# A change to a kernel

A Trainium2 kernel in raw Bass. Each change is traced through the code before it is run; then its result is given, and at the end why.

## The inputs

From the reference program:

~~~python
kernel_name = 'mk_dlrm_tower_d1_rec_r8_2b71e3'
~~~

The reference program's inputs, by name, type and shape:

~~~text
r_dense_features: float32 [2048, 128]
ids: int32 [2048, 26]
tbl_0: float32 [1000, 128]
tbl_1: float32 [1000, 128]
tbl_2: float32 [125000, 128]
tbl_3: float32 [1250, 128]
tbl_4: float32 [1000, 128]
tbl_5: float32 [12500, 128]
tbl_6: float32 [12500, 128]
tbl_7: float32 [12500, 128]
tbl_8: float32 [1000, 128]
tbl_9: float32 [1000, 128]
tbl_10: float32 [1000, 128]
tbl_11: float32 [12500, 128]
tbl_12: float32 [1000, 128]
tbl_13: float32 [1250, 128]
tbl_14: float32 [12500, 128]
tbl_15: float32 [12500, 128]
tbl_16: float32 [1000, 128]
tbl_17: float32 [1250, 128]
tbl_18: float32 [12500, 128]
tbl_19: float32 [1000, 128]
tbl_20: float32 [12500, 128]
tbl_21: float32 [1000, 128]
tbl_22: float32 [12500, 128]
tbl_23: float32 [1250, 128]
tbl_24: float32 [1000, 128]
tbl_25: float32 [1000, 128]
W_top1: float32 [607, 512]
b_top1: float32 [512]
W_top2: float32 [512, 256]
b_top2: float32 [256]
W_top3: float32 [256, 1]
~~~

## The kernel

This version passes the check below.

~~~python
import concourse.bass as bass
from concourse import mybir
from concourse.alu_op_type import AluOpType as ALU
from contextlib import ExitStack
B, F, D = 2048, 26, 128
ROWS = [1000, 1000, 125000, 1250, 1000, 12500, 12500, 12500, 1000, 1000, 1000, 12500, 1000,
        1250, 12500, 12500, 1000, 1250, 12500, 1000, 12500, 1000, 12500, 1250, 1000, 1000]
N1, N2 = 512, 256
P = 128
NF = F + 1
SMALL = min(ROWS)
LOOKUPS = (10, 9)
NO = max(LOOKUPS)
ONEHOT = [f for f in range(F) if ROWS[f] == SMALL][:NO]
GATHERED = [[f for f in range(F) if f not in ONEHOT[:k]] for k in LOOKUPS]
CH = 256
TILES = CH // P
NCH = B // CH
Q = 4
NI = NF
QS = CH // Q
PACK = 2
TILE = P // (Q // PACK)
UNITS = -(-max(len(fs) for fs in GATHERED) // 2)
NR = 2 * UNITS - 1
def units(fs):
    pairs = len(fs) - UNITS
    return [fs[2 * u:2 * u + 2] for u in range(pairs)] + [[f] for f in fs[2 * pairs:]]
UNIT = [units(fs) for fs in GATHERED]
RPP = 8
TP = SMALL // RPP
GPU = 8
GUNITS = QS // GPU
NJ = NF - 1
PAIRS = NF * (NF - 1) // 2
DIST = NF // 2
ZC = -(-PAIRS // P)
ZR = PAIRS // ZC
ZI = ZR // DIST
EARLY = 5
IDS = [[(0, 1), (1, EARLY), (EARLY, k)] for k in LOOKUPS]
LAYER2, LAYER3 = 4, 5
START = ("i0 s0 s1 i1 s2 l0 s3 l1 r0 i2 s4 l2 s5 l3 r1 s6 l4 s7 l5 r2 s8 l6 s9 l7 r3 j0 l8 j1 l9 r4 f "
         "n0 r5 n1 n2 r6 n3 n4 r7 j2 r8")
SLOT1 = "d0 j0 d1 l5 d2 d3 r0 l6 d4 d5 l7 d6 d7 r1 j1 l8 r2 f n0 n1 r3 n2 r4 n3 r5 n4 r6 r7 j2 r8"
SLOT = ["m0 j0 m1 r0 m2 m3 r1 m4 d0 d1 m5 d2 d3 l5 r2 d4 d5 l6 d6 d7 l7 r3 j1 l8 l9 r4 f n0 n1 r5 n2 r6 n3 j2 r7 n4 r8",
        "m0 j0 m1 r0 m2 m3 r1 m4 d0 d1 m5 d2 d3 l5 r2 d4 d5 l6 d6 d7 l7 r3 j1 l8 r4 f n0 n1 r5 n2 r6 n3 j2 r7 n4 r8"]
SLOT_LAST = "m0 m1 r0 m2 m3 r1 m4 d0 d1 m5 d2 d3 l5 r2 d4 d5 l6 d6 d7 l7 r3 l8 r4 f r5 r6 r7 r8"
DOTS = "d0 d1 d2 d3 d4 d5 d6 d7"
MLP = "m0 m1 m2 m3 m4 m5"
WEIGHT_DMAS = ZC + 6
DMA = 16
def steps(order):
    return [(step[0], int(step[1:] or 0)) for step in order.split()]
def before(h, par):
    return sum(LOOKUPS) * h + sum(LOOKUPS[:par])
def following(h, par):
    return (h, 1) if par == 0 else (h + 1, 0)
def pair(row):
    i, d = divmod(row, DIST)
    if i == NF - 1:
        return NJ - DIST + d, NF - 1
    i, j = divmod(i * (NJ + 1) + d + 1, NJ)
    return min(i, j), max(i, j)
assert sorted(pair(row) for row in range(PAIRS)) == [(a, b) for a in range(NF) for b in range(a + 1, NF)]
Z_DMAS = ZC + 2
def dlrm_tower(nc, dense_t, dense_f, idx, ids_t, tables, w1, b1, w2, b2, w3, y):
    fp32, fp32r, i32, i16 = mybir.dt.float32, mybir.dt.float32r, mybir.dt.int32, mybir.dt.int16
    ACT = mybir.ActivationFunctionType
    dots_dram = nc.dram_tensor("dots_scratch", (2, NI * (NJ + 1), CH), fp32, kind="Internal").ap()
    ctx = ExitStack()
    with ctx:
        def sb(name, shape, dt):
            return ctx.enter_context(nc.sbuf_tensor(name, shape, dt))
        def ps(name, shape, dt):
            return ctx.enter_context(nc.psum_tensor(name, shape, dt))
        def sem(name):
            return ctx.enter_context(nc.semaphore(name))
        feat = sb("feat", [P, 2, CH, NF], fp32)
        table_hi = sb("table_hi", [P, NO, RPP * D], fp32r)
        table_lo = sb("table_lo", [P, NO, RPP * D], fp32r)
        onehot = sb("onehot", [P, 2, RPP, CH], fp32r)
        ids_bc = sb("ids_bc", [P, NO, CH], i16)
        rows = sb("rows", [P, NR, TILES, D], fp32)
        dense_sb = sb("dense_sb", [P, CH], fp32)
        idx_sb = sb("idx_sb", [P, 2, NR * TILES], i32)
        dots = sb("dots", [P, PACK * NJ * QS], fp32)
        zt = sb("zt", [P, ZC + 1, CH], fp32)
        w1_sb = sb("w1_sb", [P, ZC + 1, N1], fp32)
        w2_sb = sb("w2_sb", [P, N1 // P, N2], fp32)
        w3_sb = sb("w3_sb", [P, N2 // P], fp32)
        b1_sb = sb("b1_sb", [P, N1 // P], fp32)
        b2_sb = sb("b2_sb", [P, N2 // P], fp32)
        h1 = sb("h1", [P, N1 // P, CH], fp32)
        y_sb = sb("y_sb", [P, B // P], fp32)
        row_i = sb("row_i", [P, 1], i32)
        row_f = sb("row_f", [P, 1], fp32)
        ident = sb("ident", [P, P], fp32)
        diag = h1[:, 2, 0:P].bitcast(i32)
        w1_dense2 = h1[:, 0:2, :].rearrange("p a b -> p (a b)")
        def raw_table(u):
            if u == NO - 1:
                return zt[:].rearrange("p c b -> p (c b)")
            home, slot = (dots[:], u) if u < 3 else (feat[:, 1].rearrange("p b f -> p (b f)"), u - 3)
            return home[:, slot * RPP * D:(slot + 1) * RPP * D]
        tr_ps = ps("tr_ps", [P, 2, CH], fp32)
        oh_ps = ps("oh_ps", [P, 2, 512], fp32)
        dot_ps = ps("dot_ps", [P, 2, 512], fp32)
        mlp_ps = ps("mlp_ps", [P, 2, 512], fp32)
        def z_of(h, par):
            if chunk(h, par) == NCH - 1:
                spare = feat[:, 0].rearrange("p b f -> p (b f)")[:, 0:(ZC + 1) * CH]
                return spare.rearrange("p (c b) -> p c b", b=CH)
            return zt[:]
        def h2_half(h, par, x):
            return z_of(h, par)[:, x, :]
        def lookup_place(u):
            return u % 2
        def lookup_back(par, u):
            return 1 if par == 0 and u == 0 else 2
        def lookup_psum(u):
            return oh_ps[:, lookup_place(u), 0:CH]
        idx_loaded = [sem(f"idx_loaded{p}") for p in range(2)]
        ids_loaded = [sem(f"ids_loaded{j}") for j in range(len(IDS[0]))]
        rows_loaded = [sem(f"rows_loaded{u}") for u in range(UNITS)]
        dense_loaded = sem("dense_loaded")
        table_loaded = [sem(f"table_loaded{u}") for u in range(NO)]
        dense_out = sem("dense_out")
        weights_loaded = sem("weights_loaded")
        slot_free = sem("slot_free")
        iotas_made = sem("iotas_made")
        ids_shifted = sem("ids_shifted")
        row_f_made = sem("row_f_made")
        ident_made = sem("ident_made")
        hi_made = sem("hi_made")
        lo_made = sem("lo_made")
        w1_summed = sem("w1_summed")
        onehot_made = sem("onehot_made")
        transposed = sem("transposed")
        transposed_out = sem("transposed_out")
        looked_up = sem("looked_up")
        looked_up_out = sem("looked_up_out")
        dots_done = sem("dots_done")
        dots_out_act = sem("dots_out_act")
        dots_out_dve = sem("dots_out_dve")
        dots_stored = sem("dots_stored")
        z_loaded = sem("z_loaded")
        last_z_loaded = sem("last_z_loaded")
        l1_done = sem("l1_done")
        h1_made = sem("h1_made")
        l2_done = sem("l2_done")
        h2_made = sem("h2_made")
        l3_done = sem("l3_done")
        y_made = sem("y_made")
        y_stored = sem("y_stored")
        def chunk(h, par):
            return 2 * h + par
        def feat_view(par, f0, nf, step):
            v = feat[:, par].rearrange("p b f -> p f b")
            return v[:, f0:f0 + step * (nf - 1) + 1:step]
        def dots_of(h, par):
            if isinstance(h, int) and chunk(h, par) == NCH - 1:
                return rows[:].rearrange("p f t d -> p (f t d)")[:, 0:PACK * NJ * QS]
            return dots[:]
        def dot_rows(t):
            return slice(TILE * t, TILE * t + PACK * NI)
        def dot_copy(h, par, v, t):
            dst = dots_of(h, par)[dot_rows(t)].rearrange("p (x g) -> p x g", g=QS)[:, :, v * GPU:(v + 1) * GPU]
            src = dot_ps[dot_rows(t), v % 2, 0:GPU * PACK * NJ].rearrange("p (g x) -> p x g", g=GPU)
            return dst, src
        block = ctx.enter_context(nc.Block())
        @block.sync
        def _(sp):
            def load_idx(h, par):
                sp.dma_start(idx_sb[:, par, :], idx[bass.ds(chunk(h, par), 1)].rearrange("a p x -> (a p) x")
                             ).then_inc(idx_loaded[par], DMA)
            def load_ids(h, par, j):
                a, b = IDS[par][j]
                src = ids_t[bass.ds(chunk(h, par), 1), a:b, :].rearrange("a f b -> a (f b)")
                sp.dma_start(ids_bc[:, a:b, :].rearrange("p f b -> p (f b)"),
                             src.broadcast_to([P, (b - a) * CH])).then_inc(ids_loaded[j], DMA)
            def load_dense(h, par):
                sp.dma_start(dense_sb[:], dense_f[bass.ds(chunk(h, par), 1)].rearrange("a p b -> (a p) b")
                             ).then_inc(dense_loaded, DMA)
            def load_table(u):
                raw = raw_table(u)
                src = tables[ONEHOT[u]].rearrange("(r c) d -> r (c d)", c=RPP)
                sp.dma_start(raw[0:120], src[0:120]).then_inc(table_loaded[u], DMA)
                sp.dma_start(raw[120:TP], src[120:TP]).then_inc(table_loaded[u], DMA)
            def next_dense(h, par):
                sp.wait_ge(dense_out, chunk(h, par) + 1)
                load_dense(*following(h, par))
            def late_ids(h, par):
                sp.wait_ge(onehot_made, before(h, par) + LOOKUPS[par])
                load_ids(*following(h, par), 2)
            def next_ids(h, par):
                late_ids(h, par)
                for j in range(2):
                    sp.wait_ge(onehot_made, before(*following(h, par)) + IDS[1 - par][j][1])
                    load_ids(h + 1, par, j)
            def next_idx(h, par):
                sp.wait_ge(transposed, (chunk(h, par) + 1) * UNITS)
                load_idx(h + 1, par)
            def make_z(h, par):
                n = chunk(h, par)
                z = z_of(h, par)
                loaded = z_loaded if n < NCH - 1 else last_z_loaded
                sp.wait_ge(dots_out_act, GUNITS * (n + 1))
                sp.wait_ge(dots_out_dve, GUNITS * (n + 1))
                products = dots_dram[par, 0:NI * NJ, :].rearrange("(i j) b -> i j b", j=NJ)
                for q in range(Q):
                    row = TILE * (q // PACK) + NI * (q % PACK)
                    own = dots_of(h, par)[row:row + NI].rearrange("p (k j g) -> p k j g", k=PACK, j=NJ)
                    sp.dma_start(products[:, :, q * QS:(q + 1) * QS], own[:, q % PACK]).then_inc(dots_stored, DMA)
                if 0 < n < NCH - 1:
                    sp.wait_ge(l3_done, n)
                sp.dma_start(z[:, ZC, :], dense_t[bass.ds(n, 1)].rearrange("a p b -> (a p) b")
                             ).then_inc(loaded, DMA)
                sp.wait_ge(dots_stored, Q * DMA * (n + 1))
                for c in range(ZC):
                    i0, m = c * ZI, min(ZI, NF - 1 - c * ZI)
                    runs = dots_dram[par, i0 * (NJ + 1) + 1:(i0 + m) * (NJ + 1) + 1, :]
                    sp.dma_start(z[0:m * DIST, c, :],
                                 runs.rearrange("(i d) b -> i d b", d=NJ + 1)[:, 0:DIST, :]
                                 ).then_inc(loaded, DMA)
                sp.dma_start(z[ZR - DIST:ZR, ZC - 1, :], dots_dram[par, NI * NJ - DIST:NI * NJ, :]
                             ).then_inc(loaded, DMA)
            load_idx(0, 0)
            load_ids(0, 0, 0)
            load_table(0)
            load_table(1)
            load_ids(0, 0, 1)
            for u in range(2, 5):
                load_table(u)
            load_ids(0, 0, 2)
            for u in range(5, NO):
                load_table(u)
            load_dense(0, 0)
            load_idx(0, 1)
            for j in range(2):
                sp.wait_ge(onehot_made, IDS[0][j][1])
                load_ids(0, 1, j)
            next_dense(0, 0)
            next_ids(0, 0)
            next_idx(0, 0)
            for c in range(ZC):
                sp.dma_start(w1_sb[0:ZR, c, :], w1[D + c * ZR:D + (c + 1) * ZR, :]).then_inc(weights_loaded, DMA)
            sp.dma_start(w1_sb[:, ZC, :], w1[0:D, :]).then_inc(weights_loaded, DMA)
            sp.wait_ge(ident_made, 1)
            sp.dma_start(w1_dense2, w1[D + PAIRS:, :]).then_inc(weights_loaded, DMA)
            sp.dma_start(w2_sb[:], w2.rearrange("(c p) n -> p c n", p=P)).then_inc(weights_loaded, DMA)
            sp.dma_start(w3_sb[:], w3).then_inc(weights_loaded, DMA)
            sp.dma_start(b1_sb[:], b1).then_inc(weights_loaded, DMA)
            sp.dma_start(b2_sb[:], b2).then_inc(weights_loaded, DMA)
            make_z(0, 0)
            next_dense(0, 1)
            next_ids(0, 1)
            next_idx(0, 1)
            for h in range(1, NCH // 2 - 1):
                make_z(h - 1, 1)
                next_dense(h, 0)
                next_ids(h, 0)
                next_idx(h, 0)
                make_z(h, 0)
                next_dense(h, 1)
                next_ids(h, 1)
                next_idx(h, 1)
            last = NCH // 2 - 1
            make_z(last - 1, 1)
            next_dense(last, 0)
            late_ids(last, 0)
            make_z(last, 0)
            make_z(last, 1)
            sp.wait_ge(y_made, NCH)
            sp.dma_start(y, y_sb[:]).then_inc(y_stored, DMA)
            sp.wait_ge(y_stored, DMA)
        @block.gpsimd
        def _(pool):
            nc.gpsimd.iota(row_i[:], [[1, 1]], base=0, channel_multiplier=-RPP)
            nc.gpsimd.iota(diag, [[1, P]], base=0, channel_multiplier=-1).then_inc(iotas_made, 1)
            def gathers(h, par):
                pool.wait_ge(idx_loaded[par], DMA * (h + 1))
                pool.sem_inc(slot_free, 1)
                for u in range(UNITS):
                    if not (isinstance(h, int) and h == 0 and par == 0):
                        pool.wait_ge(transposed, (chunk(h, par) - 1) * UNITS + u + 1)
                        pool.sem_inc(slot_free, 1)
                    for k in range(len(UNIT[par][u])):
                        g = 2 * u + k
                        for t in range(TILES):
                            nc.gpsimd.indirect_dma_start(
                                rows[:, g, t, :], None, tables[UNIT[par][u][k]],
                                bass.IndirectOffsetOnAxis(
                                    ap=idx_sb[:, par, g * TILES + t:g * TILES + t + 1], axis=0),
                            ).then_inc(rows_loaded[u], DMA)
            gathers(0, 0)
            gathers(0, 1)
            for h in range(1, NCH // 2):
                gathers(h, 0)
                gathers(h, 1)
        @block.scalar
        def _(act):
            def split_hi(u):
                act.wait_ge(table_loaded[u], 2 * DMA)
                nc.scalar.activation(table_hi[0:TP, u, :], raw_table(u)[0:TP], ACT.Copy).then_inc(hi_made, 1)
            def shift_ids(h, par, j):
                a, b = IDS[par][j]
                if isinstance(h, int) and h == 0 and par == 0 and j == 0:
                    act.wait_ge(row_f_made, 1)
                act.wait_ge(ids_loaded[j], DMA * (chunk(h, par) + 1))
                nc.scalar.activation(ids_bc[:, a:b, :], ids_bc[:, a:b, :], ACT.Identity,
                                     bias=row_f[:, 0:1]).then_inc(ids_shifted, 1)
            def dense_to_feat(h, par):
                act.wait_ge(dense_loaded, DMA * (chunk(h, par) + 1))
                nc.scalar.activation(feat_view(par, 0, 1, 1)[:, 0], dense_sb[:], ACT.Copy).then_inc(dense_out, 1)
            def transposed_to_feat(h, par, u):
                act.wait_ge(transposed, chunk(h, par) * UNITS + u + 1)
                fs = UNIT[par][u]
                m, step = len(fs), fs[-1] - fs[0]
                nc.scalar.activation(feat_view(par, fs[0] + 1, m, max(step, 1)),
                                     tr_ps[:, 0:m], ACT.Copy).then_inc(transposed_out, 1)
            def looked_up_to_feat(h, par, u):
                act.wait_ge(looked_up, before(h, par) + u + 1)
                nc.scalar.activation(feat_view(par, ONEHOT[u] + 1, 1, 1)[:, 0], lookup_psum(u),
                                     ACT.Copy).then_inc(looked_up_out, 1)
            def dots_to_sbuf(h, par, v):
                n = chunk(h, par)
                act.wait_ge(dots_done, n * GUNITS + v + 1)
                if v == 0 and not (isinstance(n, int) and n in (0, NCH - 1)):
                    act.wait_ge(dots_stored, Q * DMA * n)
                nc.scalar.activation(*dot_copy(h, par, v, 0), ACT.Copy).then_inc(dots_out_act, 1)
            def relu1(h, par, x):
                if isinstance(h, int) and h == 0 and par == 0 and x == 0:
                    act.wait_ge(weights_loaded, WEIGHT_DMAS * DMA)
                    act.wait_ge(w1_summed, 1)
                act.wait_ge(l1_done, chunk(h, par) * (N1 // P) + x + 1)
                nc.scalar.activation(h1[:, x, :], mlp_ps[:, x % 2, 0:CH], ACT.Relu,
                                     bias=b1_sb[:, x:x + 1]).then_inc(h1_made, 1)
            def relu2(h, par, x):
                act.wait_ge(l2_done, chunk(h, par) * (N2 // P) + x + 1)
                nc.scalar.activation(h2_half(h, par, x), mlp_ps[:, x, 0:CH], ACT.Relu,
                                     bias=b2_sb[:, x:x + 1]).then_inc(h2_made, 1)
            def output(h, par):
                n = chunk(h, par)
                act.wait_ge(l3_done, n + 1)
                nc.scalar.activation(y_sb[:, bass.ds(n * TILES, TILES)], mlp_ps[:, 0, 0:TILES],
                                     ACT.Copy).then_inc(y_made, 1)
            def mlp_step(h, par, step):
                if step < LAYER2:
                    relu1(h, par, step)
                if step == LAYER2:
                    for x in range(N2 // P):
                        relu2(h, par, x)
                if step == LAYER3:
                    output(h, par)
            def run(order, rows=None, done=None, after=None, old=None):
                for kind, x in steps(order):
                    if kind == "i":
                        shift_ids(*rows, x)
                    if kind == "j":
                        shift_ids(*after, x)
                    if kind == "d":
                        dots_to_sbuf(*done, x)
                    if kind == "r":
                        transposed_to_feat(*rows, x)
                    if kind == "f":
                        dense_to_feat(*rows)
                    if kind == "l":
                        looked_up_to_feat(*rows, x)
                    if kind == "n":
                        looked_up_to_feat(*after, x)
                    if kind == "s":
                        split_hi(x)
                    if kind == "m":
                        mlp_step(*old, x)
            act.wait_ge(iotas_made, 1)
            nc.scalar.activation(row_f[:], row_i[:], ACT.Copy).then_inc(row_f_made, 1)
            run(START, rows=(0, 0), after=(0, 1))
            run(SLOT1, rows=(0, 1), done=(0, 0), after=(1, 0))
            for h in range(1, NCH // 2):
                run(SLOT[0], rows=(h, 0), done=(h - 1, 1), after=(h, 1), old=(h - 1, 0))
                if h < NCH // 2 - 1:
                    run(SLOT[1], rows=(h, 1), done=(h, 0), after=(h + 1, 0), old=(h - 1, 1))
            last = NCH // 2 - 1
            run(SLOT_LAST, rows=(last, 1), done=(last, 0), old=(last - 1, 1))
            run(DOTS, done=(last, 1))
            run(MLP, old=(last, 0))
            run(MLP, old=(last, 1))
        @block.vector
        def _(dve):
            dve.wait_ge(iotas_made, 1)
            nc.vector.tensor_scalar(ident[:], diag, 0.0, None, ALU.is_equal).then_inc(ident_made, 1)
            def split_lo(u):
                dve.wait_ge(hi_made, u + 1)
                nc.vector.tensor_tensor(table_lo[0:TP, u, :], raw_table(u)[0:TP],
                                        table_hi[0:TP, u, :].bitcast(fp32), ALU.subtract).then_inc(lo_made, 1)
            def make_onehot(h, par, u):
                starts = [a for a, b in IDS[par]]
                if u in starts:
                    dve.wait_ge(ids_shifted, chunk(h, par) * len(IDS[0]) + starts.index(u) + 1)
                if not (isinstance(h, int) and h == 0 and par == 0 and u < 2):
                    dve.wait_ge(looked_up, before(h, par) + u + 1 - lookup_back(par, u))
                for c in range(RPP):
                    last = nc.vector.tensor_scalar(onehot[0:TP, lookup_place(u), c, :],
                                                   ids_bc[0:TP, u, :], float(c), None, ALU.is_equal)
                last.then_inc(onehot_made, 1)
            def dots_to_sbuf(h, par, v):
                n = chunk(h, par)
                dve.wait_ge(dots_done, n * GUNITS + v + 1)
                if v == 0 and not (isinstance(n, int) and n in (0, NCH - 1)):
                    dve.wait_ge(dots_stored, Q * DMA * n)
                nc.vector.tensor_copy(*dot_copy(h, par, v, 1)).then_inc(dots_out_dve, 1)
            def slot(dot, cur=None, after=None):
                late = range(EARLY, LOOKUPS[cur[1]]) if cur else ()
                for u in late[:2]:
                    make_onehot(*cur, u)
                for v in range(GUNITS):
                    dots_to_sbuf(*dot, v)
                    if v in (3, 5, 7) and EARLY + v // 2 + 1 in late:
                        make_onehot(*cur, EARLY + v // 2 + 1)
                if isinstance(dot[0], int) and dot == (0, 0):
                    dve.wait_ge(weights_loaded, WEIGHT_DMAS * DMA)
                    nc.vector.tensor_tensor(w1_sb[:, ZC, :], w1_sb[:, ZC, :], w1_dense2,
                                            ALU.add).then_inc(w1_summed, 1)
                if after:
                    for u in range(EARLY):
                        make_onehot(*after, u)
            for u in range(LOOKUPS[0]):
                make_onehot(0, 0, u)
                split_lo(u)
            for u in range(EARLY):
                make_onehot(0, 1, u)
            slot(dot=(0, 0), cur=(0, 1), after=(1, 0))
            for h in range(1, NCH // 2 - 1):
                slot(dot=(h - 1, 1), cur=(h, 0), after=(h, 1))
                slot(dot=(h, 0), cur=(h, 1), after=(h + 1, 0))
            last = NCH // 2 - 1
            slot(dot=(last - 1, 1), cur=(last, 0), after=(last, 1))
            slot(dot=(last, 0), cur=(last, 1))
            slot(dot=(last, 1))
        @block.tensor
        def _(pe):
            def is_first(h, par, u=0):
                return isinstance(h, int) and h == 0 and par == 0 and u == 0
            def transposes(h, par, u):
                loads = [DMA * TILES * len(UNIT[p][u]) for p in range(2)]
                pe.wait_ge(rows_loaded[u], sum(loads) * h + sum(loads[:par + 1]))
                if is_first(h, par, u):
                    pe.wait_ge(ident_made, 1)
                else:
                    pe.wait_ge(transposed_out, chunk(h, par) * UNITS + u)
                for k in range(len(UNIT[par][u])):
                    for t in range(TILES):
                        last = nc.tensor.transpose(tr_ps[:, k, t * P:(t + 1) * P], rows[:, 2 * u + k, t, :], ident[:])
                last.then_inc(transposed, 1)
            def lookup(h, par, u):
                m = before(h, par) + u
                new_table = isinstance(h, int) and h == 0 and par == 0
                if new_table:
                    pe.wait_ge(hi_made, u + 1)
                pe.wait_ge(onehot_made, m + 1)
                if not (isinstance(m, int) and m < 2):
                    pe.wait_ge(looked_up_out, m + 1 - lookup_back(par, u))
                for part in (table_hi, table_lo):
                    if part is table_lo and new_table:
                        pe.wait_ge(lo_made, u + 1)
                    for c in range(RPP):
                        last = nc.tensor.matmul(lookup_psum(u), part[0:TP, u, c * D:(c + 1) * D],
                                                onehot[0:TP, lookup_place(u), c, :],
                                                start=(part is table_hi and c == 0),
                                                stop=(part is table_lo and c == RPP - 1))
                last.then_inc(looked_up, 1)
            def dot_products(h, par, v):
                n = chunk(h, par)
                if v == 0:
                    pe.wait_ge(transposed_out, UNITS * (n + 1))
                    pe.wait_ge(looked_up_out, before(h, par) + LOOKUPS[par])
                    pe.wait_ge(dense_out, n + 1)
                if not (isinstance(n, int) and n == 0 and v < 2):
                    pe.wait_ge(dots_out_act, n * GUNITS + v - 1)
                    pe.wait_ge(dots_out_dve, n * GUNITS + v - 1)
                for gi in range(GPU):
                    for t in range(Q // PACK):
                        b0 = Q * (v * GPU + gi) + PACK * t
                        batches = feat[:, par, b0:b0 + PACK, :]
                        last = nc.tensor.matmul(dot_ps[dot_rows(t), v % 2, gi * PACK * NJ:(gi + 1) * PACK * NJ],
                                                batches.rearrange("p q f -> p (q f)"),
                                                batches[:, :, 0:NJ],
                                                start=True, stop=True)
                last.then_inc(dots_done, 1)
            def layer1(h, par, x):
                n = chunk(h, par)
                first = isinstance(n, int) and n == 0
                if x == 0:
                    if n < NCH - 1:
                        pe.wait_ge(z_loaded, DMA * Z_DMAS * (n + 1))
                    else:
                        pe.wait_ge(last_z_loaded, DMA * Z_DMAS)
                    if first:
                        pe.wait_ge(weights_loaded, WEIGHT_DMAS * DMA)
                        pe.wait_ge(w1_summed, 1)
                    else:
                        pe.wait_ge(y_made, n)
                if x == 1 and not first:
                    pe.wait_ge(h2_made, n * (N2 // P))
                if x >= 2:
                    pe.wait_ge(h1_made, n * (N1 // P) + x - 1)
                for c in range(ZC + 1):
                    m = ZR if c < ZC else P
                    last = nc.tensor.matmul(mlp_ps[:, x % 2, 0:CH], w1_sb[0:m, c, x * P:(x + 1) * P],
                                            z_of(h, par)[0:m, c, :], start=(c == 0), stop=(c == ZC))
                last.then_inc(l1_done, 1)
            def layer2(h, par):
                n = chunk(h, par)
                for x in range(N2 // P):
                    for c in range(N1 // P):
                        if x == 0 and c in (0, N1 // P - 1):
                            pe.wait_ge(h1_made, (N1 // P) * (n + 1) - (c == 0))
                        last = nc.tensor.matmul(mlp_ps[:, x, 0:CH], w2_sb[:, c, x * P:(x + 1) * P],
                                                h1[:, c, :], start=(c == 0), stop=(c == N1 // P - 1))
                    last.then_inc(l2_done, 1)
            def layer3(h, par):
                pe.wait_ge(h2_made, (N2 // P) * (chunk(h, par) + 1))
                for t in range(TILES):
                    for c in range(N2 // P):
                        last = nc.tensor.matmul(mlp_ps[:, 0, t:t + 1], h2_half(h, par, c)[:, t * P:(t + 1) * P],
                                                w3_sb[:, c:c + 1], start=(c == 0), stop=(c == N2 // P - 1))
                last.then_inc(l3_done, 1)
            def mlp_step(h, par, step):
                if step < LAYER2:
                    layer1(h, par, step)
                if step == LAYER2:
                    layer2(h, par)
                if step == LAYER3:
                    layer3(h, par)
            def run(order, rows=None, done=None, after=None, old=None):
                for kind, x in steps(order):
                    if kind == "d":
                        dot_products(*done, x)
                    if kind == "r":
                        transposes(*rows, x)
                    if kind == "l":
                        lookup(*rows, x)
                    if kind == "n":
                        lookup(*after, x)
                    if kind == "m":
                        mlp_step(*old, x)
            run(START, rows=(0, 0), after=(0, 1))
            run(SLOT1, rows=(0, 1), done=(0, 0), after=(1, 0))
            for h in range(1, NCH // 2):
                run(SLOT[0], rows=(h, 0), done=(h - 1, 1), after=(h, 1), old=(h - 1, 0))
                if h < NCH // 2 - 1:
                    run(SLOT[1], rows=(h, 1), done=(h, 0), after=(h + 1, 0), old=(h - 1, 1))
            last = NCH // 2 - 1
            run(SLOT_LAST, rows=(last, 1), done=(last, 0), old=(last - 1, 1))
            run(DOTS, done=(last, 1))
            run(MLP, old=(last, 0))
            run(MLP, old=(last, 1))
def kernel(**inputs):
    import numpy as np
    import concourse.bacc as bacc
    from concourse.bass_utils import run_bass_kernel_spmd
    nc = bacc.Bacc("TRN2", target_bir_lowering=False, num_devices=1)
    ids = np.ascontiguousarray(inputs["ids"])
    dense = np.asarray(inputs["r_dense_features"])
    ids16 = ids.view(np.int16).reshape(B, F, -1)[:, :, 0]
    def grouped(a):
        return a.reshape(Q, QS, -1).transpose(1, 0, 2).reshape(CH, -1)
    idx = np.zeros((NCH, P, NR, TILES), ids.dtype)
    for n in range(NCH):
        for u, fs in enumerate(UNIT[n % 2]):
            unit_ids = grouped(ids[n * CH:(n + 1) * CH, fs]).reshape(TILES, P, len(fs))
            idx[n, :, 2 * u:2 * u + len(fs)] = unit_ids.transpose(1, 2, 0)
    place = {ab: row for row, ab in enumerate((a, b) for a in range(NF) for b in range(a + 1, NF))}
    order = np.r_[0:D, [D + place[pair(row)] for row in range(PAIRS)], D + PAIRS:2 * D + PAIRS]
    arrays = {
        "dense_t": dense.reshape(NCH, CH, D).transpose(0, 2, 1),
        "idx": idx.reshape(NCH, P, NR * TILES),
        "dense_f": np.stack([grouped(dense[n * CH:(n + 1) * CH]).T for n in range(NCH)]),
        "ids_t": np.stack([grouped(ids16[n * CH:(n + 1) * CH, ONEHOT]).T for n in range(NCH)]),
    }
    for f in range(F):
        arrays[f"tbl_{f}"] = inputs[f"tbl_{f}"]
    arrays["W_top1"], arrays["W_top2"] = np.asarray(inputs["W_top1"])[order], inputs["W_top2"]
    for name in ("b_top1", "b_top2", "W_top3"):
        arrays[name] = np.asarray(inputs[name]).reshape(-1, P).T
    arrays = {name: np.ascontiguousarray(a) for name, a in arrays.items()}
    aps = {name: nc.dram_tensor(name + "_dram", a.shape, mybir.dt.from_np(a.dtype), kind="ExternalInput").ap()
           for name, a in arrays.items()}
    y = nc.dram_tensor("y_dram", (P, B // P), mybir.dt.float32, kind="ExternalOutput").ap()
    dlrm_tower(nc, aps["dense_t"], aps["dense_f"], aps["idx"], aps["ids_t"], [aps[f"tbl_{f}"] for f in range(F)],
               aps["W_top1"], aps["b_top1"], aps["W_top2"], aps["b_top2"], aps["W_top3"], y)
    r = run_bass_kernel_spmd(nc, [{name + "_dram": a for name, a in arrays.items()}], core_ids=[0])
    return r.results[0]["y_dram"].T.reshape(B, 1)
~~~

## The check

Each version is built for the chip and then run in the instruction-level simulator with its race detector on. The run must end, and the outputs must be finite and agree with the reference within bounds. A version can fail by a data race, a semaphore race, a deadlock, NaN or inf, wrong values, a read of memory that it has not written, or a refusal by the build. The simulator fills memory that was never written with NaN and refuses most reads of bytes that still belong to an earlier tile.

## Change 1, to the kernel above

~~~diff
--- before.py
+++ after.py
@@ -39,15 +39,17 @@
 ZI = ZR // DIST
 EARLY = 5
 IDS = [[(0, 1), (1, EARLY), (EARLY, k)] for k in LOOKUPS]
-LAYER2, LAYER3 = 4, 5
+LAYER2 = 4
+HALF = RPP // 2
+HALVES = 3
 START = ("i0 s0 s1 i1 s2 l0 s3 l1 r0 i2 s4 l2 s5 l3 r1 s6 l4 s7 l5 r2 s8 l6 s9 l7 r3 j0 l8 j1 l9 r4 f "
          "n0 r5 n1 n2 r6 n3 n4 r7 j2 r8")
 SLOT1 = "d0 j0 d1 l5 d2 d3 r0 l6 d4 d5 l7 d6 d7 r1 j1 l8 r2 f n0 n1 r3 n2 r4 n3 r5 n4 r6 r7 j2 r8"
-SLOT = ["m0 j0 m1 r0 m2 m3 r1 m4 d0 d1 m5 d2 d3 l5 r2 d4 d5 l6 d6 d7 l7 r3 j1 l8 l9 r4 f n0 n1 r5 n2 r6 n3 j2 r7 n4 r8",
-        "m0 j0 m1 r0 m2 m3 r1 m4 d0 d1 m5 d2 d3 l5 r2 d4 d5 l6 d6 d7 l7 r3 j1 l8 r4 f n0 n1 r5 n2 r6 n3 j2 r7 n4 r8"]
-SLOT_LAST = "m0 m1 r0 m2 m3 r1 m4 d0 d1 m5 d2 d3 l5 r2 d4 d5 l6 d6 d7 l7 r3 l8 r4 f r5 r6 r7 r8"
+SLOT = ["m0 j0 m1 r0 m2 m3 r1 m4 d0 d1 d2 d3 l5 r2 d4 d5 l6 d6 d7 l7 r3 j1 l8 l9 r4 f n0 n1 r5 n2 r6 n3 j2 r7 n4 r8",
+        "m0 j0 m1 r0 m2 m3 r1 m4 d0 d1 d2 d3 l5 r2 d4 d5 l6 d6 d7 l7 r3 j1 l8 r4 f n0 n1 r5 n2 r6 n3 j2 r7 n4 r8"]
+SLOT_LAST = "m0 m1 r0 m2 m3 r1 m4 d0 d1 d2 d3 l5 r2 d4 d5 l6 d6 d7 l7 r3 l8 r4 f r5 r6 r7 r8"
 DOTS = "d0 d1 d2 d3 d4 d5 d6 d7"
-MLP = "m0 m1 m2 m3 m4 m5"
+MLP = "m0 m1 m2 m3 m4"
 WEIGHT_DMAS = ZC + 6
 DMA = 16
 def steps(order):
@@ -79,7 +81,7 @@
         feat = sb("feat", [P, 2, CH, NF], fp32)
         table_hi = sb("table_hi", [P, NO, RPP * D], fp32r)
         table_lo = sb("table_lo", [P, NO, RPP * D], fp32r)
-        onehot = sb("onehot", [P, 2, RPP, CH], fp32r)
+        onehot = sb("onehot", [P, HALVES, HALF, CH], fp32r)
         ids_bc = sb("ids_bc", [P, NO, CH], i16)
         rows = sb("rows", [P, NR, TILES, D], fp32)
         dense_sb = sb("dense_sb", [P, CH], fp32)
@@ -88,9 +90,10 @@
         zt = sb("zt", [P, ZC + 1, CH], fp32)
         w1_sb = sb("w1_sb", [P, ZC + 1, N1], fp32)
         w2_sb = sb("w2_sb", [P, N1 // P, N2], fp32)
-        w3_sb = sb("w3_sb", [P, N2 // P], fp32)
+        w3_sb = sb("w3_sb", [P, N2], fp32)
         b1_sb = sb("b1_sb", [P, N1 // P], fp32)
-        b2_sb = sb("b2_sb", [P, N2 // P], fp32)
+        b2_sb = sb("b2_sb", [P, N2], fp32)
+        h2 = sb("h2", [P, TILES, N2], fp32)
         h1 = sb("h1", [P, N1 // P, CH], fp32)
         y_sb = sb("y_sb", [P, B // P], fp32)
         row_i = sb("row_i", [P, 1], i32)
@@ -112,12 +115,12 @@
                 spare = feat[:, 0].rearrange("p b f -> p (b f)")[:, 0:(ZC + 1) * CH]
                 return spare.rearrange("p (c b) -> p c b", b=CH)
             return zt[:]
-        def h2_half(h, par, x):
-            return z_of(h, par)[:, x, :]
         def lookup_place(u):
             return u % 2
         def lookup_back(par, u):
             return 1 if par == 0 and u == 0 else 2
+        def onehot_half(m, half):
+            return onehot[0:TP, (2 * m + half) % HALVES]
         def lookup_psum(u):
             return oh_ps[:, lookup_place(u), 0:CH]
         idx_loaded = [sem(f"idx_loaded{p}") for p in range(2)]
@@ -136,9 +139,9 @@
         lo_made = sem("lo_made")
         w1_summed = sem("w1_summed")
         onehot_made = sem("onehot_made")
+        onehot_read = sem("onehot_read")
         transposed = sem("transposed")
         transposed_out = sem("transposed_out")
-        looked_up = sem("looked_up")
         looked_up_out = sem("looked_up_out")
         dots_done = sem("dots_done")
         dots_out_act = sem("dots_out_act")
@@ -150,7 +153,6 @@
         h1_made = sem("h1_made")
         l2_done = sem("l2_done")
         h2_made = sem("h2_made")
-        l3_done = sem("l3_done")
         y_made = sem("y_made")
         y_stored = sem("y_stored")
         def chunk(h, par):
@@ -191,12 +193,12 @@
                 sp.wait_ge(dense_out, chunk(h, par) + 1)
                 load_dense(*following(h, par))
             def late_ids(h, par):
-                sp.wait_ge(onehot_made, before(h, par) + LOOKUPS[par])
+                sp.wait_ge(onehot_made, 2 * (before(h, par) + LOOKUPS[par]))
                 load_ids(*following(h, par), 2)
             def next_ids(h, par):
                 late_ids(h, par)
                 for j in range(2):
-                    sp.wait_ge(onehot_made, before(*following(h, par)) + IDS[1 - par][j][1])
+                    sp.wait_ge(onehot_made, 2 * (before(*following(h, par)) + IDS[1 - par][j][1]))
                     load_ids(h + 1, par, j)
             def next_idx(h, par):
                 sp.wait_ge(transposed, (chunk(h, par) + 1) * UNITS)
@@ -213,7 +215,7 @@
                     own = dots_of(h, par)[row:row + NI].rearrange("p (k j g) -> p k j g", k=PACK, j=NJ)
                     sp.dma_start(products[:, :, q * QS:(q + 1) * QS], own[:, q % PACK]).then_inc(dots_stored, DMA)
                 if 0 < n < NCH - 1:
-                    sp.wait_ge(l3_done, n)
+                    sp.wait_ge(l1_done, N1 // P * n)
                 sp.dma_start(z[:, ZC, :], dense_t[bass.ds(n, 1)].rearrange("a p b -> (a p) b")
                              ).then_inc(loaded, DMA)
                 sp.wait_ge(dots_stored, Q * DMA * (n + 1))
@@ -238,7 +240,7 @@
             load_dense(0, 0)
             load_idx(0, 1)
             for j in range(2):
-                sp.wait_ge(onehot_made, IDS[0][j][1])
+                sp.wait_ge(onehot_made, 2 * IDS[0][j][1])
                 load_ids(0, 1, j)
             next_dense(0, 0)
             next_ids(0, 0)
@@ -249,9 +251,9 @@
             sp.wait_ge(ident_made, 1)
             sp.dma_start(w1_dense2, w1[D + PAIRS:, :]).then_inc(weights_loaded, DMA)
             sp.dma_start(w2_sb[:], w2.rearrange("(c p) n -> p c n", p=P)).then_inc(weights_loaded, DMA)
-            sp.dma_start(w3_sb[:], w3).then_inc(weights_loaded, DMA)
+            sp.dma_start(w3_sb[:], w3.broadcast_to([P, N2])).then_inc(weights_loaded, DMA)
             sp.dma_start(b1_sb[:], b1).then_inc(weights_loaded, DMA)
-            sp.dma_start(b2_sb[:], b2).then_inc(weights_loaded, DMA)
+            sp.dma_start(b2_sb[:], b2.broadcast_to([P, N2])).then_inc(weights_loaded, DMA)
             make_z(0, 0)
             next_dense(0, 1)
             next_ids(0, 1)
@@ -271,7 +273,7 @@
             late_ids(last, 0)
             make_z(last, 0)
             make_z(last, 1)
-            sp.wait_ge(y_made, NCH)
+            sp.wait_ge(y_made, TILES * NCH)
             sp.dma_start(y, y_sb[:]).then_inc(y_stored, DMA)
             sp.wait_ge(y_stored, DMA)
         @block.gpsimd
@@ -320,7 +322,7 @@
                 nc.scalar.activation(feat_view(par, fs[0] + 1, m, max(step, 1)),
                                      tr_ps[:, 0:m], ACT.Copy).then_inc(transposed_out, 1)
             def looked_up_to_feat(h, par, u):
-                act.wait_ge(looked_up, before(h, par) + u + 1)
+                act.wait_ge(onehot_read, 2 * (before(h, par) + u + 1))
                 nc.scalar.activation(feat_view(par, ONEHOT[u] + 1, 1, 1)[:, 0], lookup_psum(u),
                                      ACT.Copy).then_inc(looked_up_out, 1)
             def dots_to_sbuf(h, par, v):
@@ -336,23 +338,9 @@
                 act.wait_ge(l1_done, chunk(h, par) * (N1 // P) + x + 1)
                 nc.scalar.activation(h1[:, x, :], mlp_ps[:, x % 2, 0:CH], ACT.Relu,
                                      bias=b1_sb[:, x:x + 1]).then_inc(h1_made, 1)
-            def relu2(h, par, x):
-                act.wait_ge(l2_done, chunk(h, par) * (N2 // P) + x + 1)
-                nc.scalar.activation(h2_half(h, par, x), mlp_ps[:, x, 0:CH], ACT.Relu,
-                                     bias=b2_sb[:, x:x + 1]).then_inc(h2_made, 1)
-            def output(h, par):
-                n = chunk(h, par)
-                act.wait_ge(l3_done, n + 1)
-                nc.scalar.activation(y_sb[:, bass.ds(n * TILES, TILES)], mlp_ps[:, 0, 0:TILES],
-                                     ACT.Copy).then_inc(y_made, 1)
             def mlp_step(h, par, step):
                 if step < LAYER2:
                     relu1(h, par, step)
-                if step == LAYER2:
-                    for x in range(N2 // P):
-                        relu2(h, par, x)
-                if step == LAYER3:
-                    output(h, par)
             def run(order, rows=None, done=None, after=None, old=None):
                 for kind, x in steps(order):
                     if kind == "i":
@@ -394,30 +382,51 @@
                 dve.wait_ge(hi_made, u + 1)
                 nc.vector.tensor_tensor(table_lo[0:TP, u, :], raw_table(u)[0:TP],
                                         table_hi[0:TP, u, :].bitcast(fp32), ALU.subtract).then_inc(lo_made, 1)
+            def make_half(h, par, u, half):
+                starts = [a for a, b in IDS[par]]
+                if half == 0 and u in starts:
+                    dve.wait_ge(ids_shifted, chunk(h, par) * len(IDS[0]) + starts.index(u) + 1)
+                m = before(h, par) + u
+                if 2 * m + half >= HALVES:
+                    dve.wait_ge(onehot_read, 2 * m + half + 1 - HALVES)
+                for c in range(HALF):
+                    last = nc.vector.tensor_scalar(onehot_half(m, half)[:, c, :], ids_bc[0:TP, u, :],
+                                                   float(half * HALF + c), None, ALU.is_equal)
+                last.then_inc(onehot_made, 1)
             def make_onehot(h, par, u):
-                starts = [a for a, b in IDS[par]]
-                if u in starts:
-                    dve.wait_ge(ids_shifted, chunk(h, par) * len(IDS[0]) + starts.index(u) + 1)
-                if not (isinstance(h, int) and h == 0 and par == 0 and u < 2):
-                    dve.wait_ge(looked_up, before(h, par) + u + 1 - lookup_back(par, u))
-                for c in range(RPP):
-                    last = nc.vector.tensor_scalar(onehot[0:TP, lookup_place(u), c, :],
-                                                   ids_bc[0:TP, u, :], float(c), None, ALU.is_equal)
-                last.then_inc(onehot_made, 1)
+                for half in range(2):
+                    make_half(h, par, u, half)
             def dots_to_sbuf(h, par, v):
                 n = chunk(h, par)
                 dve.wait_ge(dots_done, n * GUNITS + v + 1)
                 if v == 0 and not (isinstance(n, int) and n in (0, NCH - 1)):
                     dve.wait_ge(dots_stored, Q * DMA * n)
                 nc.vector.tensor_copy(*dot_copy(h, par, v, 1)).then_inc(dots_out_dve, 1)
-            def slot(dot, cur=None, after=None):
-                late = range(EARLY, LOOKUPS[cur[1]]) if cur else ()
-                for u in late[:2]:
-                    make_onehot(*cur, u)
+            def layer3(h, par):
+                n = chunk(h, par)
+                if n:
+                    dve.wait_ge(y_made, n * TILES)
+                for t in range(TILES):
+                    dve.wait_ge(l2_done, n * TILES + t + 1)
+                    nc.vector.tensor_tensor(h2[:, t, :], mlp_ps[:, t, 0:N2], b2_sb[:], ALU.add).then_inc(h2_made, 1)
+                for t in range(TILES):
+                    dve.wait_ge(h2_made, n * TILES + t + 1)
+                    nc.vector.scalar_tensor_tensor(h2[:, t, :], h2[:, t, :], 0.0, w3_sb[:], ALU.max, ALU.mult,
+                                                   accum_out=y_sb[:, n * TILES + t:n * TILES + t + 1]
+                                                   ).then_inc(y_made, 1)
+            def slot(dot, cur=None, after=None, old=None):
+                late = [(u, half) for u in range(EARLY, LOOKUPS[cur[1]]) for half in range(2)] if cur else []
+                for u, half in late[:HALVES]:
+                    make_half(*cur, u, half)
+                if old:
+                    layer3(*old)
                 for v in range(GUNITS):
                     dots_to_sbuf(*dot, v)
-                    if v in (3, 5, 7) and EARLY + v // 2 + 1 in late:
-                        make_onehot(*cur, EARLY + v // 2 + 1)
+                    if v in (3, 5):
+                        for u, half in late[v:v + 2]:
+                            make_half(*cur, u, half)
+                for u, half in late[7:]:
+                    make_half(*cur, u, half)
                 if isinstance(dot[0], int) and dot == (0, 0):
                     dve.wait_ge(weights_loaded, WEIGHT_DMAS * DMA)
                     nc.vector.tensor_tensor(w1_sb[:, ZC, :], w1_sb[:, ZC, :], w1_dense2,
@@ -426,18 +435,20 @@
                     for u in range(EARLY):
                         make_onehot(*after, u)
             for u in range(LOOKUPS[0]):
+                split_lo(u)
                 make_onehot(0, 0, u)
-                split_lo(u)
             for u in range(EARLY):
                 make_onehot(0, 1, u)
             slot(dot=(0, 0), cur=(0, 1), after=(1, 0))
-            for h in range(1, NCH // 2 - 1):
-                slot(dot=(h - 1, 1), cur=(h, 0), after=(h, 1))
-                slot(dot=(h, 0), cur=(h, 1), after=(h + 1, 0))
+            for h in range(1, NCH // 2):
+                slot(dot=(h - 1, 1), cur=(h, 0), after=(h, 1), old=(h - 1, 0))
+                if h < NCH // 2 - 1:
+                    slot(dot=(h, 0), cur=(h, 1), after=(h + 1, 0), old=(h - 1, 1))
             last = NCH // 2 - 1
-            slot(dot=(last - 1, 1), cur=(last, 0), after=(last, 1))
-            slot(dot=(last, 0), cur=(last, 1))
+            slot(dot=(last, 0), cur=(last, 1), old=(last - 1, 1))
             slot(dot=(last, 1))
+            layer3(last, 0)
+            layer3(last, 1)
         @block.tensor
         def _(pe):
             def is_first(h, par, u=0):
@@ -458,18 +469,20 @@
                 new_table = isinstance(h, int) and h == 0 and par == 0
                 if new_table:
                     pe.wait_ge(hi_made, u + 1)
-                pe.wait_ge(onehot_made, m + 1)
                 if not (isinstance(m, int) and m < 2):
                     pe.wait_ge(looked_up_out, m + 1 - lookup_back(par, u))
-                for part in (table_hi, table_lo):
-                    if part is table_lo and new_table:
-                        pe.wait_ge(lo_made, u + 1)
-                    for c in range(RPP):
-                        last = nc.tensor.matmul(lookup_psum(u), part[0:TP, u, c * D:(c + 1) * D],
-                                                onehot[0:TP, lookup_place(u), c, :],
-                                                start=(part is table_hi and c == 0),
-                                                stop=(part is table_lo and c == RPP - 1))
-                last.then_inc(looked_up, 1)
+                for half in range(2):
+                    pe.wait_ge(onehot_made, 2 * m + half + 1)
+                    for part in (table_hi, table_lo):
+                        if half == 0 and part is table_lo and new_table:
+                            pe.wait_ge(lo_made, u + 1)
+                        for c in range(HALF):
+                            row = half * HALF + c
+                            last = nc.tensor.matmul(lookup_psum(u), part[0:TP, u, row * D:(row + 1) * D],
+                                                    onehot_half(m, half)[:, c, :],
+                                                    start=(part is table_hi and row == 0),
+                                                    stop=(part is table_lo and row == RPP - 1))
+                    last.then_inc(onehot_read, 1)
             def dot_products(h, par, v):
                 n = chunk(h, par)
                 if v == 0:
@@ -500,9 +513,9 @@
                         pe.wait_ge(weights_loaded, WEIGHT_DMAS * DMA)
                         pe.wait_ge(w1_summed, 1)
                     else:
-                        pe.wait_ge(y_made, n)
+                        pe.wait_ge(h2_made, n * TILES - 1)
                 if x == 1 and not first:
-                    pe.wait_ge(h2_made, n * (N2 // P))
+                    pe.wait_ge(h2_made, n * TILES)
                 if x >= 2:
                     pe.wait_ge(h1_made, n * (N1 // P) + x - 1)
                 for c in range(ZC + 1):
@@ -512,27 +525,18 @@
                 last.then_inc(l1_done, 1)
             def layer2(h, par):
                 n = chunk(h, par)
-                for x in range(N2 // P):
+                for t in range(TILES):
                     for c in range(N1 // P):
-                        if x == 0 and c in (0, N1 // P - 1):
+                        if t == 0 and c in (0, N1 // P - 1):
                             pe.wait_ge(h1_made, (N1 // P) * (n + 1) - (c == 0))
-                        last = nc.tensor.matmul(mlp_ps[:, x, 0:CH], w2_sb[:, c, x * P:(x + 1) * P],
-                                                h1[:, c, :], start=(c == 0), stop=(c == N1 // P - 1))
+                        last = nc.tensor.matmul(mlp_ps[:, t, 0:N2], h1[:, c, t * P:(t + 1) * P],
+                                                w2_sb[:, c, :], start=(c == 0), stop=(c == N1 // P - 1))
                     last.then_inc(l2_done, 1)
-            def layer3(h, par):
-                pe.wait_ge(h2_made, (N2 // P) * (chunk(h, par) + 1))
-                for t in range(TILES):
-                    for c in range(N2 // P):
-                        last = nc.tensor.matmul(mlp_ps[:, 0, t:t + 1], h2_half(h, par, c)[:, t * P:(t + 1) * P],
-                                                w3_sb[:, c:c + 1], start=(c == 0), stop=(c == N2 // P - 1))
-                last.then_inc(l3_done, 1)
             def mlp_step(h, par, step):
                 if step < LAYER2:
                     layer1(h, par, step)
                 if step == LAYER2:
                     layer2(h, par)
-                if step == LAYER3:
-                    layer3(h, par)
             def run(order, rows=None, done=None, after=None, old=None):
                 for kind, x in steps(order):
                     if kind == "d":
@@ -582,8 +586,9 @@
     for f in range(F):
         arrays[f"tbl_{f}"] = inputs[f"tbl_{f}"]
     arrays["W_top1"], arrays["W_top2"] = np.asarray(inputs["W_top1"])[order], inputs["W_top2"]
-    for name in ("b_top1", "b_top2", "W_top3"):
-        arrays[name] = np.asarray(inputs[name]).reshape(-1, P).T
+    arrays["b_top1"] = np.asarray(inputs["b_top1"]).reshape(-1, P).T
+    for name in ("b_top2", "W_top3"):
+        arrays[name] = np.asarray(inputs[name]).reshape(1, N2)
     arrays = {name: np.ascontiguousarray(a) for name, a in arrays.items()}
     aps = {name: nc.dram_tensor(name + "_dram", a.shape, mybir.dt.from_np(a.dtype), kind="ExternalInput").ap()
            for name, a in arrays.items()}
~~~

### Trace

1. The hunks in order.
- Constants: `LAYER3` goes; `HALF = 4` and `HALVES = 3` come; `m5` leaves every schedule string.
- Buffers: `onehot` becomes [P,3,4,256]; `w3_sb` and `b2_sb` become [P,256]; `h2` [P,2,256] is new.
- Helpers: `h2_half` goes, `onehot_half` comes.
- Semaphores: `looked_up` and `l3_done` go, `onehot_read` comes.
- SP: waits on `onehot_made` are doubled; `make_z` waits `l1_done`; w3 and b2 are broadcast; the final wait is `TILES * NCH`.
- ACT: `relu2` and `output` go; the lookup copy waits `onehot_read`.
- DVE: `make_half`, `layer3`, new `slot`; `split_lo` moves ahead of `make_onehot`.
- PE: lookup in halves, `layer2` with operands swapped, `layer3` removed, new waits on mlp_ps.
- Host: b2 and W3 become (1,256).

2. Space, since the total is near the limit. UNITS = 9, NR = 17, ZC = 3. Bytes per partition: feat 55296, the two tables 81920, onehot 12288, ids_bc 5120, rows 17408, dense_sb 1024, idx_sb 272, dots 13312, zt 4096, w1 8192, w2 4096, w3 1024, b1 16, b2 1024, h2 2048, h1 4096, y_sb 64, row_i and row_f 8, ident 512. The sum is 211816. The usable space is about 208 KiB, about 212,800 bytes. The old total was 211832 (onehot +4096, minus 4080 for w3, b2 and h2), so the new one is 16 bytes smaller. It fits.

3. Is a one-hot slot overwritten while PE reads it? Block i = 2m+half sits in slot i%3. DVE waits `onehot_read, 2 * m + half + 1 - HALVES`, which is i-2. Block i-3 has been read when the count is i-2. For i = 3 the wait is 1; for i = 19 it is 17. PE increments once per half on the last matmul, and the Trainium skill's TensorE page says that matmuls complete in program order. PE waits `onehot_made, 2 * m + half + 1`, exactly the block it reads. Closed.

4. Does the split accumulation keep its value? Half 0 runs hi rows 0-3 and lo rows 0-3; half 1 runs hi and lo rows 4-7. `start` is set only for hi row 0, `stop` only for lo row 7, and no other group enters that bank of `oh_ps` between. DVE compares with `half * HALF + c`, matching `row`. ACT waits `2 * (before + u + 1)`, so both halves are in. The bank is reused after `looked_up_out`, kept unchanged: m = 19 (par 0, u 0) follows u = 8 in the same bank, with back 1.

5. Does DVE's new start order deadlock? `split_lo(u)` waits for `s{u}` on ACT. For u = 3, `s3` follows `l0`, which needs blocks 0 and 1, already made. For u = 4, `s4` follows `l1 r0 i2`; lookup 1 needs blocks 2 and 3, and block 3 needs only read count 1. `s6` follows `l3`, `s7` follows `l4`, `s8` follows `l5`: each needs one-hots of a smaller u than the split waiting. `s9` follows `l6`, made before `split_lo(7)`. Block 19 waits for count 17, half 0 of lookup 8; its `lo_made` 9 and `looked_up_out` 7 come earlier. No cycle.

6. Can raw tables in feat[:,1] be overwritten early? `n0` on ACT waits `onehot_read` 22. Lookup 9 precedes it on PE and waited `lo_made` 10 in half 0. All splits have finished.

7. The slots. For cur par 0, `late` has 10 halves, taken as 0-2, 3-4, 5-6, 7-9; for par 1 it has 8: 0-2, 3-4, 5-6, 7. None is lost. At v = 3 the halves (6,1),(7,0) need both reads of lookup 5. In SLOT, `l5` follows `d3`, and `d4` needs DVE copies only through v = 2. In SLOT1 `l6` stands before `d4` and needs (6,1), made after copy 3, whose `d3` is earlier. `l7` there needs (7,1), made after copy 5, whose `d5` is earlier. At v = 5, (8,0) needs lookup 6, and `l6` precedes `d6`. Block (9,1) waits for half 0 of lookup 8, whose (8,0) exists. No cycle.

8. Doubled SP waits. `late_ids` waits `2 * (before + LOOKUPS)`: 20 for chunk 0, 38 for chunk 1. The early group waits 22, then 30, before reloading ids. Both halves have then read their ids, since the increments are on the last compare. Nothing overwrites ids between halves.

9. MLP banks. layer1 x = 0 of chunk n writes bank 0 after `h2_made` 2n-1, the add of t = 0 of chunk n-1; x = 1 writes bank 1 after 2n. For n = 1 these are 1 and 2, for n = 7 they are 13 and 14. layer2 t = 0 overwrites bank 0 after `h1_made` 4n+3, so relu x = 2 has read it; t = 1 follows 4n+4. PE, ACT and DVE therefore never share a bank: DVE may read bank 1 while PE or ACT uses bank 0.

10. Is h1 overwritten while layer2 of the previous chunk (t = 1) still reads it? relu1 x = 0 waits `l1_done` of chunk n, whose last matmul is issued after all of layer2(n-1). In-order matmul completion closes it. The first use of h1 still waits `w1_summed`.

11. zt reuse. `make_z` for chunk n waits `l1_done` 4n, all layer1 matmuls of chunks 0 to n-1. h2 no longer lives in z, so no later reader remains. Chunk 7 uses feat[:,0], read by dots of chunk 6, which `dots_out_act` and `dots_out_dve` at 64 imply.

12. New layer2 shapes: lhsT h1 [128,128 batch], rhs w2 [128,256], output [128 batch,256] in one bank. b2 and w3 broadcast along partitions fit this. The result for batch t*128+p lands in y_sb[p, 2n+t], the former place.

13. DVE layer3. The add has one PSUM input, which the PSUM page allows. The same-engine read of h2 waits `h2_made` 2n+t+1; the next chunk's overwrite waits `y_made` 2n. `scalar_tensor_tensor` computes max(h2,0)*w3 in place with equal addresses, all fp32, and accumulates into one y column. The Trainium skill does not say which operation this accumulator applies; a sum is what the call evidently intends, and the builder's definition is not printed. b2 and w3 are covered by DVE's wait for all 9*16 weight increments in slot (0,0).

14. Does `layer3(*old)` before the dot copies block? PE runs `m0..m4` before `d0`, and those need ACT relus, z and the earlier `h2_made`. The three halves ahead of it need reads through (4,1), supplied by `n4` of the previous slot, and ids from `j2` there. The tail pairs layer3(3,0) and (3,1) with two `MLP` runs; `y_made` ends at 16, as SP waits. Removed names have no printed user left.

15. No fault was found. The riskiest access is layer1 overwriting mlp_ps bank 0 with DVE adds pending, closed by `pe.wait_ge(h2_made, n * TILES - 1)`; the remaining doubt is the accumulator's definition. The forecast is a pass.

Verdict before the run: it passes the check (chance of passing: 88 in 100).

### Result

The version passed the check. It also gave the right result on a Trainium2 chip.

## Why change 1 passed

A near version failed with a data race:

~~~text
RaceCondition: Single-core race (core 0)
WRITE(h2) without proper synchronization with prior op WRITE(h2) which is DVE instruction #711, but this WRITE is only synchronized with DVE instructions through #710.
Prior Instruction I-2778 : DVE TensorScalarPtr wait:S[h2_made]>=13 out=[dt.float32@h2_set:[[512, 128], [1, 256]], dt.float32@y_sb_set+12:[[16, 128], [1, 1]]] in=[dt.float32@h2_set:[[512, 128], [1, 256]], 0, dt.float32@w3_sb_set:[[256, 128], [1, 256]]] op0=AluOpType.max reverse0=False op1=AluOpType.mult reverse1=False apply_transpose=False is_tensor_scalar_addr=False is_scalar_tensor_tensor=True is_tensor_tensor_scan=False negate_second_output=False  update:S[y_made]++1
[cut]
~~~

From that version to this one:

~~~diff
--- before.py
+++ after.py
@@ -405,4 +405,6 @@
             def layer3(h, par):
                 n = chunk(h, par)
+                if n:
+                    dve.wait_ge(y_made, n * TILES)
                 for t in range(TILES):
                     dve.wait_ge(l2_done, n * TILES + t + 1)
~~~

`h2` is one buffer for all chunks, and in `layer3` only DVE touches it: an add writes each half, then `scalar_tensor_tensor` rewrites it in place. The easiest break is the next chunk's add starting without an ordered completion of that rewrite. `dve.wait_ge(y_made, n * TILES)` closes it, since each rewrite increments `y_made`.

The near version lacks exactly that wait. Its prior instruction waits `h2_made` >= 13 and writes `y_sb_set+12`, so n = 6, t = 0. The later write is not printed; it is likely chunk 7's add for t = 0, because the tail runs `layer3(last, 0)` and `layer3(last, 1)` back to back. Chunk 6's second add brings `h2_made` to 14, and PE's `h2_made` wait for chunk 7 and then `l2_done` carry that back to DVE. This fits "only synchronized with DVE instructions through #710", with #711 the rewrite. With n = 7 the added wait asks for 14, both rewrites of chunk 6 included.

The rule comes from the message: queue order on DVE does not count as synchronization between two writes. The Vector page states the neighbouring read-after-write case as unsafe without a semaphore. What the missing wait does on a chip is not run. The passing version gave the right result in the simulator and on the chip.

The trace in hindsight. The forecast was right. Step 13 decided it: "the next chunk's overwrite waits `y_made` 2n" is the line the near version lacks, 14 for chunk 7. Step 15 ranks the `mlp_ps` bank reuse as riskiest instead; that reuse is sound, by `h2_made` 13 and 14 there. The recount agrees on 211816 bytes, block 19 waiting for 17, and ids waits 20, 38, 22 and 30. Step 13 rested on an unprinted definition of the accumulator; the right values settle that it sums here.

To carry over. When a buffer moves to one engine that both fills it and rewrites it in place, check that the next round's first write waits on the last rewrite's semaphore, above all in a tail where two rounds run back to back.
